# A change to a kernel

A Trainium2 kernel in raw Bass. Each change is traced through the code before it is run; then its result is given, and at the end why.

## The inputs

From the reference program:

~~~python
kernel_name = 'mk_hybrid_d4_jaxref_r8_8521d3'
~~~

The reference program's inputs, by name, type and shape:

~~~text
L0_attn_a_X: float32 [8, 512, 128]
L0_attn_a_Wq: float32 [128, 128]
L0_attn_a_Wv: float32 [128, 128]
L0_attn_a_q_norm_w: float32 [16, 8]
L0_attn_a_v_norm_w: float32 [16, 8]
L0_attn_b_Wq: float32 [128, 128]
L0_attn_b_Wk: float32 [128, 128]
L0_attn_b_Wv: float32 [128, 128]
L0_ffn_gate_w: float32 [8, 128]
L0_ffn_expert_bias: float32 [8]
L0_ffn_w_up: float32 [8, 512, 128]
L0_ffn_w_down: float32 [8, 128, 512]
L1_attn_a_Wqkv: float32 [128, 384]
L1_attn_a_bqkv: float32 [384]
L1_attn_a_Wout: float32 [128, 128]
L1_attn_a_bout: float32 [128]
L1_attn_b_Wk: float32 [128, 128]
L1_attn_b_Wq: float32 [128, 128]
L1_attn_b_Wv: float32 [128, 128]
L1_ffn_Wg: float32 [128, 8]
L1_ffn_bg: float32 [8]
L1_ffn_W1: float32 [8, 128, 512]
L1_ffn_b1: float32 [8, 512]
L1_ffn_W2: float32 [8, 512, 128]
L1_ffn_b2: float32 [8, 128]
L2_attn_a_Wq: float32 [128, 128]
L2_attn_a_bq: float32 [128]
L2_attn_a_Wk: float32 [128, 128]
L2_attn_a_bk: float32 [128]
L2_attn_a_Wv: float32 [128, 128]
L2_attn_a_bv: float32 [128]
L2_attn_a_Wo: float32 [128, 128]
L2_attn_a_bo: float32 [128]
L2_attn_b_w_qkv: float32 [128, 384]
L2_attn_b_w_proj: float32 [128, 128]
L2_attn_b_b_proj: float32 [128]
L2_attn_b_ln_gamma: float32 [128]
L2_attn_b_ln_beta: float32 [128]
L2_ffn_w_gate: float32 [352, 128]
L2_ffn_w_up: float32 [352, 128]
L2_ffn_w_down: float32 [128, 352]
L3_attn_a_qkv_w: float32 [384, 128]
L3_attn_a_qkv_b: float32 [384]
L3_attn_a_proj_w: float32 [128, 128]
L3_attn_a_proj_b: float32 [128]
L3_attn_b_w_norm_in: float32 [128]
L3_attn_b_w_norm_out: float32 [128]
L3_attn_b_router_w1: float32 [128, 64]
L3_attn_b_router_w2: float32 [64, 3]
L3_attn_b_router_b2: float32 [3]
L3_attn_b_ttt_w1: float32 [128, 32]
L3_attn_b_ttt_b1: float32 [32]
L3_attn_b_ttt_w2: float32 [32, 32]
L3_attn_b_ttt_b2: float32 [32]
L3_attn_b_lambdas: float32 [8]
L3_attn_b_slr_wq1: float32 [128, 32]
L3_attn_b_slr_wq2: float32 [128, 32]
L3_attn_b_slr_wk1: float32 [128, 32]
L3_attn_b_slr_wk2: float32 [128, 32]
L3_attn_b_slr_wv: float32 [128, 32]
L3_attn_b_slr_wo: float32 [32, 128]
L3_attn_b_slr_lam: float32 []
L3_attn_b_landmarks: float32 [64, 128]
L3_attn_b_mix_w: float32 [256, 128]
L3_attn_b_bus_compress: float32 [128, 128]
L3_attn_b_bus_expand: float32 [128, 128]
L3_attn_b_bus_publish: float32 [128, 128]
L3_ffn_w_gate: float32 [352, 128]
L3_ffn_w_up: float32 [352, 128]
L3_ffn_w_down: float32 [128, 352]
~~~

## The kernel

This version passes the check below. Parts that the changes do not touch are left out, as marked.

~~~python
import math
from contextlib import ExitStack
import numpy as np
import concourse.bass as bass
from concourse import mybir
FP32 = mybir.dt.float32
BF16 = mybir.dt.bfloat16
I32 = mybir.dt.int32
U32 = mybir.dt.uint32
ALU = mybir.AluOpType
ACT = mybir.ActivationFunctionType
AX = mybir.AxisListType
B, S, D = 8, 512, 128
P = 128
NT = B * S // P
TB = S // P
H, HD = 16, 8
# ... lines 18 to 32 left out
        self.sem, self.base, self.per = sem, PRIME, 0
# ... lines 34 to 39 left out
    def upto(self, n):
        return self.base + n
# ... lines 42 to 75 left out
        self.sem, self.count = core.ctx.enter_context(core.nc.semaphore(name)), 0
# ... lines 77 to 80 left out
SIGNALS = [
    "dve_step", "pool_step", "stats_ready", "rstd_ready", "norm_ready", "pool_norm_ready", "normT_in_psum", "normT_ready",
    "xT_ready", "proj_in_psum", "proj_read", "qv_ready", "scores_ready", "scores_read", "probs_kept", "spare_ready",
    "spare_read", "first_piece", "q_pieces_ready", "k_pieces_ready", "bias_added", "max_ready", "scoresT_ready",
    "probs_ready", "pv_ready", "pv_read", "pvT_ready", "pvT_read", "attn_ready", "attnT_in_psum", "attnT_ready", "out_ready",
    "out_read", "up_ready", "act_ready", "down_ready", "down_read", "gate_ready", "exp_ready", "quant_ready",
# ... lines 87 to 104 left out
def load_stage(core, dram):
# ... lines 106 to 150 left out
    dram_now = {name: src for name, src in dram.items() if name not in LATER}
    core.loads_pending = 16 * (len(dram_now) - 1)
    for name, src in dram_now.items():
        if name != "X":
            core.w[name] = core.sb(name, [P if n == 0 else x for n, x in enumerate(src.shape)])
    with nc.Block() as block:
        @block.sync
        def _(sp):
            sp.dma_start(core.X[:, :, :], token_view(dram["X"])).then_inc(done, 16)
            for name, src in dram_now.items():
                if name != "X":
                    dst = core.w[name][tuple(slice(0, x) for x in src.shape)]
                    sp.dma_start(dst, src).then_inc(core.loads, 16)
# ... lines 164 to 221 left out
def norm_stage(core, name):
    nc = core.nc
    with ExitStack() as ctx:
# ... lines 225 to 283 left out
        def _(act):
            for b in range(B):
                act.wait_ge(normT_in_psum.sem, normT_in_psum.upto(b + 1))
                act.activation(core.XNT[:, b * S:(b + 1) * S], ps[:, b % 4, :], ACT.Copy).then_inc(normT_ready.sem, 1)
# ... lines 288 to 290 left out
class RowNorm:
# ... lines 292 to 331 left out
    def read_transposes(self, act, b):
        act.wait_ge(self.T_in_psum.sem, self.T_in_psum.upto(b + 1))
        act.activation(self.core.XNT[:, b * S:(b + 1) * S], self.banks[b % len(self.banks)], ACT.Copy).then_inc(self.T_ready.sem, 1)
    def wait_T(self, eng, b):
        eng.wait_ge(self.T_ready.sem, self.T_ready.upto(b + 1))
    def end(self):
        self.core.end(1, self.sig)
Q_ROWS = ((0, 8, 24), (16, 40), (32,))
# ... lines 340 to 345 stand in the diff
    scale = 1.0 if grouped else 1.0 / math.sqrt(HD)
    causal = not grouped
    first_q = [P * k if causal else 0 for k in range(TB)]
    keys = [P * (q + 1) if causal else S for q in range(TB)]
    q_chunks = ((3,), (2,), (1, 0)) if causal else ((3,), (2,), (1,), (0,))
    k_chunks = ((0,), (1,), (2, 3)) if causal else ((0,), (1,), (2,), (3,))
    NC = len(k_chunks)
    L = 2 * NC
    QUADS = 4
    STEPS = QUADS * L
    ALL = B * STEPS
    width = [sum(S - first_q[k] for k in c) for c in k_chunks]
    RING = 3
    VW = HD + 1
# ... lines 360 to 362 left out
    with ExitStack() as ctx:
# ... lines 364 to 369 left out
        qs, ks = [[part[:, u * PAIRS * S:(u + 1) * PAIRS * S].rearrange("p (c s) -> p c s", s=S) for u in range(2)]
                  for part in room]
# ... lines 372 to 374 left out
        v1 = [x[:, :, 0:H * VW].rearrange("p t (h c) -> p t h c", c=VW) for x in v_row]
# ... lines 376 to 384 left out
        ao = sb("ao", [P, TB, D])
# ... lines 386 to 393 left out
        if grouped:
# ... lines 395 to 400 left out
        ps_x = psum("ps_x", [P, S])
        ps_xb = ps_x[:, :].bitcast(BF16)
        rows = RowNorm(core, sb, [ps_t[u][:, :] for u in range(2)])
        sig = core.begin(spare_ready=1, spare_read=1, first_piece=1, q_pieces_ready=1, k_pieces_ready=1, scores_ready=1, scores_read=1,
                         max_ready=1, scoresT_ready=1, probs_ready=1, probs_kept=1, pv_ready=1, pv_read=1,
                         bias_added=1, stats_ready=1, rstd_ready=1, out_ready=1, out_read=1, dve_step=1, pool_step=1, v_zeroed=2)
        (spare_ready, spare_read, first_piece, q_pieces_ready, k_pieces_ready, scores_ready, scores_read, max_ready, scoresT_ready,
         probs_ready, probs_kept, pv_ready, pv_read, bias_added, stats_ready, rstd_ready, out_ready, out_read,
# ... lines 409 to 412 left out
        if grouped:
# ... lines 414 to 416 left out
        def steps():
            for T in range(-2 * STEPS, ALL + L + 3):
                yield T, T // STEPS, T // L % QUADS, T % L
        def normed_at(T):
            n = (T + 2 * STEPS - L) // 2 + 1
            return n if T >= L - 2 * STEPS and T % 2 == 0 and n < B else None
        def spare_uses(b, g, l):
            if g == 0:
# ... lines 425 to 431 left out
                if l == 3 and 0 <= b - 1 < B:
                    yield "back", QUADS * b - 1
# ... lines 434 to 444 left out
            if g > 0 and l == 3 and 0 <= b < B:
                yield "back", QUADS * b + g - 1
            if g == 3 and l == 1 and 0 <= b + 1 < B:
                yield "max", 2 * (b + 1)
        use = {}
        for T, b, g, l in steps():
            for what in spare_uses(b, g, l):
                use[what] = len(use)
        def in_spare(eng, what, n):
            eng.wait_ge(spare_ready.sem, spare_ready.upto(use[what, n] + 1))
# ... lines 455 to 457 left out
        def split(eng, ch, n, a, k):
            t0, t1 = turn[a][0][:, :], turn[a][1][:, :]
            p0, p1, p2 = [x[:, :] for x in piece[a]]
            whole = rope is not None or grouped
            if k == 0 and rope is not None:
                eng.wait_ge(spare_read.sem, spare_read.upto(use["qk"[a] + "_swapped", n] + 1))
                ch.link(eng.tensor_tensor(t0, t0, t1, ALU.add))
            if k == 1:
                if grouped:
                    eng.wait_ge(regrouped[a], 64 * (n + 1))
                elif rope is None:
                    eng.wait_ge(spare_read.sem, spare_read.upto(use["qk"[a], n] + 1))
# ... lines 470 to 482 left out
        def _(sp):
            def store_pieces(n, a):
# ... lines 485 to 488 left out
                for part, rows in zip(piece[a], (Q_ROWS, K_ROWS)[a]):
                    for r in rows:
                        sp.dma_start(stack[a, :, r:r + HD].rearrange("b r c s -> b (r c) s"), part[:, :]).then_inc(pieces_stored[a].sem, 16)
            def place_stack(n, half):
                for a in range(2):
                    sp.wait_ge(pieces_stored[a].sem, pieces_stored[a].after(PLACES * (n + 1)))
                if n >= 2:
                    sp.wait_ge(scoresT_ready.sem, scoresT_ready.upto((n - 2) * STEPS + (2 * half + 2) * L))
                for a, dst in enumerate((qs[n % 2], ks[n % 2])):
                    for hh in range(2):
                        sp.dma_start(dst[64 * hh:64 * hh + STACK, 4 * half:4 * half + 4, :],
                                     stack[a, 2 * hh + half]).then_inc(stack_ready[half].sem, 16)
            def place_max(n):
                b, half = n // 2, n % 2
                sp.wait_ge(spare_read.sem, spare_read.upto(use["max", n] + 1))
# ... lines 504 to 506 left out
            def regroup(n, a):
                sp.wait_ge(spare_read.sem, spare_read.upto(use["qk"[a], n] + 1))
# ... lines 509 to 518 left out
            for T, b, g, l in steps():
                if g == 0 and l == 0 and 0 <= b + 1 < B:
                    place_stack(b + 1, 1)
                if grouped and g == 0 and 0 <= b + 2 < B and l in (1, 3):
                    regroup(b + 2, l // 2)
                if T == -L:
# ... lines 525 to 536 left out
        def _(pe):
# ... lines 538 to 555 left out
            def scores(n):
                b, g, l = n // STEPS, n // L % QUADS, n % L
                c, p = l // 2, l % 2
                j = 2 * g + p
                if n >= 1:
                    pe.wait_ge(scores_read.sem, scores_read.upto(2 * n - 1))
                if l == 0 and g % 2 == 0:
                    pe.wait_ge(stack_ready[g // 2].sem, stack_ready[g // 2].after(4 * (b + 1)))
                off = 0
                ps = [ps_s[(2 * n + hh) % RING] for hh in range(2)]
                for qt in q_chunks[c]:
                    for hh in range(2):
                        r = slice(64 * hh, 64 * hh + STACK)
                        mm = pe.matmul(ps[hh][:, off:off + keys[qt]], qs[b % 2][r, j, qt * P:(qt + 1) * P],
                                       ks[b % 2][r, j, 0:keys[qt]], start=True, stop=not causal, skip_group_check=True)
                    if causal:
                        for h in range(2):
                            for hh in range(2):
                                r = slice(64 * hh, 64 * hh + 64)
                                mm = pe.matmul(ps[hh][:, off + P * qt:off + P * (qt + 1)], core.half_ident[r, h, :],
                                               core.half_qk[r, h, :], start=False, stop=(h == 1), skip_group_check=True)
                    off += keys[qt]
                mm.then_inc(scores_ready.sem, 1)
            def values(n):
                G, c = n // NC, n % NC
                b, g = G // QUADS, G % QUADS
# ... lines 582 to 584 left out
                if c == 0:
                    pe.wait_ge(pv_read.sem, pv_read.upto(G))
                    if g == 0:
                        pe.wait_ge(spare_read.sem, spare_read.upto(use["v", b] + 1))
# ... lines 589 to 598 left out
            def spare(what, n):
                pe.wait_ge(spare_read.sem, spare_read.upto(use[what, n]))
                if what == "q":
                    rows.wait_T(pe, n)
                if what in ("q", "q_swapped", "k", "k_swapped"):
                    k = ("q", "q_swapped", "k", "k_swapped").index(what) if rope is not None else "qk".index(what)
                    mm = pe.matmul(ps_x[:, :], w[:, k * P:(k + 1) * P], core.XNT[:, n * S:(n + 1) * S], start=True, stop=True)
                elif what == "v":
                    k = 4 if rope is not None else 2
                    for t in range(TB):
                        mm = pe.matmul(ps_x[:, t * P:(t + 1) * P], core.XNT[:, n * S + t * P:n * S + (t + 1) * P],
# ... lines 610 to 615 left out
                elif what == "back":
                    pe.wait_ge(pv_read.sem, pv_read.upto(n + 1))
                    for t in range(TB):
                        mm = pe.transpose(ps_x[:, t * P:(t + 1) * P], oT[:, t * P:(t + 1) * P], core.identf[:, :])
                elif what == "attnT":
                    for t in range(TB):
                        mm = pe.transpose(ps_x[:, t * P:(t + 1) * P], ao[:, t, :], core.identf[:, :])
                else:
                    for t in range(TB):
                        mm = pe.matmul(ps_x[:, t * P:(t + 1) * P], aoT[:, t * P:(t + 1) * P], wo[:, :], start=True, stop=True)
                mm.then_inc(spare_ready.sem, 1)
            rows.transposes(pe, 0)
            for T, b, g, l in steps():
                if normed_at(T) is not None:
                    rows.transposes(pe, normed_at(T))
                if T == 0:
                    pe.wait_ge(v_zeroed.sem, v_zeroed.upto(2))
# ... lines 633 to 641 stand in the diff
                    spare(what, n)
        @block.scalar
        def _(act):
            def exponentials(T, b, g, l):
                c, p = l // 2, l % 2
                n = T // 2
                act.wait_ge(scoresT_ready.sem, scoresT_ready.upto(T + 1))
# ... lines 649 to 653 left out
            def read_group(G):
                act.wait_ge(pv_ready.sem, pv_ready.upto(NC * (G + 1)))
                if G > 0:
                    in_spare(act, "back", G - 1)
                act.activation(oT[:, :], ps_v[:, :], ACT.Copy).then_inc(pv_read.sem, 1)
            def read_projection(what, n):
                a = "qk".index(what)
                in_spare(act, what, n)
                if grouped:
                    if n >= 1:
                        act.wait_ge(flat_stored, 16 * (2 * n - 1 + a))
                    act.activation(flat[a][:, :], ps_x[:, :], ACT.Copy).then_inc(spare_read.sem, 1)
                else:
# ... lines 667 to 672 stand in the diff
                if normed_at(T) is not None:
                    rows.normalise(act, normed_at(T))
                    rows.read_transposes(act, normed_at(T))
                if T == -STEPS:
                    act.wait_ge(v_zeroed.sem, v_zeroed.upto(2))
                if 0 <= T < ALL:
                    exponentials(T, b, g, l)
                if g == 0 and rope is None and 0 <= b + 2 < B and l in (0, 2):
                    read_projection("qk"[l // 2], b + 2)
                if g == 1 and l == 0 and projected and 0 <= b - 1 < B:
                    in_spare(act, "attnT", b - 1)
                    act.activation(aoT[:, :], ps_x[:, :], ACT.Copy).then_inc(spare_read.sem, 1)
                if g == 1 and l == 3 and 0 <= b < B or g == 3 and l == 2 and 0 <= b + 1 < B:
                    n = 2 * b + 1 if g == 1 else 2 * (b + 1)
                    in_spare(act, "max", n)
                    if n >= 1:
                        act.wait_ge(max_placed[(n - 1) % 2].sem, max_placed[(n - 1) % 2].after(2 * ((n - 1) // 2 + 1)))
                    act.activation(mT[:, :], ps_xb[0:24, 0:S], ACT.Copy).then_inc(spare_read.sem, 1)
                if l == 2 and 0 <= QUADS * b + g - 1 < QUADS * B:
                    read_group(QUADS * b + g - 1)
                if g == 1 and l == 5 and v_bias is None and 0 <= b + 1 < B:
                    n = b + 1
# ... lines 695 to 709 stand in the diff
            rows.roots(pool, 1)
            for u in range(2):
                pool.memset(v_row[u][:, :, :], 1.0).then_inc(v_zeroed.sem, 1)
            ch = Chain(pool_step, pool, 0)
            def keep(T, b, g, l):
                c, p = l // 2, l % 2
                pool.wait_ge(probs_ready.sem, probs_ready.upto(2 * T + 2))
# ... lines 717 to 729 left out
            def finish_output(n):
                x = (core.XN if grouped else core.X)[:, n * TB:(n + 1) * TB, :]
                if normed or grouped:
                    pool.wait_ge(out_ready.sem, out_ready.upto(n + 1))
                else:
                    pool.wait_ge(spare_read.sem, spare_read.upto(use["out", n] + 1))
# ... lines 736 to 738 left out
                pool.tensor_tensor(x, x, y[:, :, :], ALU.add).then_inc(out_read.sem, 1)
# ... lines 740 to 760 left out
        def _(dve):
            ch = Chain(dve_step, dve, 0)
            def maxima(n):
                b, g, l = n // STEPS, n // L % QUADS, n % L
# ... lines 765 to 773 left out
            def split_maxima(n):
                b, half = n // 2, n % 2
                dve.wait_ge(scores_read.sem, scores_read.upto(2 * (b * STEPS + (2 * half + 2) * L)))
                if n >= 1:
                    in_spare(dve, "max", n - 1)
                src = negm[:, :, :, 4 * half:4 * half + 4]
                for k in range(3):
                    place = m_piece[:, :, :, k, :]
                    e = dve.tensor_copy(place, src)
# ... lines 783 to 786 left out
                    dst = (m_rest, m_tmp)[k][:, :, :, :]
                    ch.link(dve.tensor_tensor(dst, src, place, ALU.subtract))
                    src = dst
            def rotate(what, n):
# ... lines 791 to 794 left out
                dve.scalar_tensor_tensor(turn[a][k][:, :], ps_x[:, :], qk_bias[:, 2 * a + k:2 * a + k + 1], rope[:, k, :],
                                         ALU.add, ALU.mult).then_inc(spare_read.sem, 1)
            def subtract_first(what, n):
# ... lines 798 to 801 left out
                dve.tensor_tensor(turn[a][1][:, :], ps_x[:, :], piece[a][0][:, :], ALU.subtract).then_inc(spare_read.sem, 1)
            def weighted(G):
                in_spare(dve, "back", G)
                pv = ps_x[:, :].rearrange("p (t h c) -> p t h c", t=TB, c=32)
                if eps:
                    ch.link(dve.tensor_scalar(den[:, :, :], pv[:, :, :, HD], eps, None, ALU.add))
                    ch.link(dve.reciprocal(rec[:, :, :], den[:, :, :]))
                else:
                    ch.link(dve.reciprocal(rec[:, :, :], pv[:, :, :, HD]))
                r = rec[:, :, :].rearrange("p t (h a) -> p t h a", a=1).broadcast_to([P, TB, 4, HD])
                c = G % QUADS * 32
                if projected and c == 0 and G > 0:
# ... lines 814 to 829 stand in the diff
                if n >= 1:
                    dve.wait_ge(out_read.sem, out_read.upto(n))
                if not normed:
                    dve.tensor_tensor(y[:, :, :], po, bo[:, :].rearrange("p (a d) -> p a d", a=1).broadcast_to([P, TB, D]),
                                      ALU.add).then_inc(spare_read.sem, 1)
                    return
                dve.wait_ge(bias_added.sem, bias_added.upto(n + 1))
                dve.tensor_tensor(y[:, :, :], core.XN[:, n * TB:(n + 1) * TB, :], po, ALU.add).then_inc(spare_read.sem, 1)
                dve.wait_ge(spare_read.sem, spare_read.upto(use["out", n] + 1))
# ... lines 839 to 845 left out
            def normalise(n):
# ... lines 847 to 849 left out
                e.then_inc(out_ready.sem, 1)
# ... lines 851 to 853 left out
            for T, b, g, l in steps():
                if 0 <= T + 3 * L < ALL:
                    maxima(T + 3 * L)
                if l == 4 and 0 <= QUADS * b + g - 1 < QUADS * B:
                    weighted(QUADS * b + g - 1)
                if g == 0 and 0 <= b + 2 < B:
                    if rope is not None and l in (0, 1, 2, 5):
                        rotate({0: "q", 1: "q_swapped", 2: "k", 5: "k_swapped"}[l], b + 2)
                    if rope is None and not grouped and l in (0, 2):
                        subtract_first("qk"[l // 2], b + 2)
                if T == -2 * STEPS + L:
                    for k in range(6):
                        split(dve, ch, 0, 1, k)
                if normed_at(T) is not None:
# ... lines 868 to 875 stand in the diff
                    add_output(b - 1)
                if g == 1 and l == 5 and v_bias is not None and 0 <= b + 1 < B:
                    n = b + 1
                    in_spare(dve, "v", n)
                    if n >= 2:
                        dve.wait_ge(pv_ready.sem, pv_ready.upto((n - 1) * QUADS * NC))
                    dve.tensor_tensor(v1[n % 2][:, :, :, 0:HD], ps_x[:, :].rearrange("p (t h d) -> p t h d", t=TB, d=HD),
                                      v_bias[:, :].rearrange("p (a h d) -> p a h d", a=1, d=HD).broadcast_to([P, TB, H, HD]),
                                      ALU.add).then_inc(spare_read.sem, 1)
                if g == 2 and l == L - 1 and 0 <= b + 1 < B:
# ... lines 886 to 891 left out
    spare_ready.per = spare_read.per = len(use)
# ... lines 893 to 897 left out
    first_piece.per = 2 * B * (rope is None and not grouped)
    pv_ready.per, pv_read.per = B * QUADS * NC, B * QUADS
    bias_added.per = B * normed
    stats_ready.per = rstd_ready.per = B * normed
    out_ready.per = B * (normed or grouped)
    out_read.per = B
# ... lines 904 to 910 left out
def batch_norm_stage(core, name):
    nc = core.nc
    with ExitStack() as ctx:
# ... lines 914 to 927 left out
        sig = core.begin(dve_step=12, stats_ready=1, out_ready=1, sum_ready=1, rstd_ready=1)
        dve_step, stats_ready, out_ready, sum_ready, rstd_ready = sig
# ... lines 930 to 932 left out
        def _(dve):
            dve.memset(average[:, :], 1.0 / P).then_inc(made, 1)
            with dve.Fori(0, B) as i:
# ... lines 936 to 945 left out
                dve.wait_ge(out_ready.sem, out_ready.at(i, 1))
# ... lines 947 to 961 left out
        def _(pe):
            pe.wait_ge(made, 1)
            with pe.Fori(0, B) as i:
                pe.wait_ge(stats_ready.sem, stats_ready.at(i, 1))
                pe.matmul(ps[:, :], average[:, :], both[:, :], start=True, stop=True).then_inc(out_ready.sem, 1)
    core.end(B, sig)
def single_head_attention_stage(core, name, w):
    nc = core.nc
    scale = 1.0 / math.sqrt(D)
    with ExitStack() as ctx:
# ... lines 972 to 988 left out
        sig = core.begin(dve_step=1, qT_in_psum=B + 1, qT_ready=B + 1, tokens_in_psum=B, v_ready=B, scores_ready=B * TB,
                         max_ready=B * TB, probs_ready=B * TB, pvT_ready=B * TB, pvT_read=B * TB, out_ready=B, out_read=B, out_added=B)
        (dve_step, qT_in_psum, qT_ready, v_in_psum, v_ready, scores_ready, max_ready, probs_ready,
         probsT_in_psum, probsT_ready, out_ready, out_read, out_added) = sig
# ... lines 993 to 998 left out
        def _(pe):
# ... lines 1000 to 1010 left out
            def scores(b, qt):
                m, n = b * TB + qt, P * (qt + 1)
                if qt == 0:
                    pe.wait_ge(qT_ready.sem, qT_ready.upto(b + 2))
                if m >= 2:
                    pe.wait_ge(probs_ready.sem, probs_ready.upto(m - 1))
                pe.matmul(ps_s[m % 2][:, 0:n], qT[b % 2][:, qt * P:n], core.XNT[:, b * S:b * S + n], start=True, stop=False,
                          skip_group_check=True)
                pe.matmul(ps_s[m % 2][:, qt * P:n], core.identb[:, :], core.mask_qk[:, :], start=False, stop=True,
                          skip_group_check=True).then_inc(scores_ready.sem, 1)
# ... lines 1021 to 1028 left out
            def attend(b, qt):
                pe.wait_ge(probsT_ready.sem, probsT_ready.upto(b * TB + qt + 1))
                if qt == 0:
                    pe.wait_ge(v_ready.sem, v_ready.upto(b + 1))
                    if b >= 1:
                        pe.wait_ge(out_read.sem, out_read.upto(b))
# ... lines 1035 to 1037 left out
                if qt == TB - 1:
                    mm.then_inc(out_ready.sem, 1)
            pe.matmul(ps_q[:, 0:D], w[:, 0:D], w[:, D:2 * D], start=True, stop=True).then_inc(qT_in_psum.sem, 1)
            for i, qt in steps():
                if 0 <= i < B:
                    scores(i, qt)
# ... lines 1044 to 1055 left out
        def _(act):
            def exponentials(b, qt):
# ... lines 1058 to 1061 left out
                if b >= 3 and qt == 0:
                    act.wait_ge(out_read.sem, out_read.upto(b - 2))
# ... lines 1064 to 1066 left out
            act.activation(wqk[:, :], ps_q[:, 0:D], ACT.Copy, scale=scale).then_inc(qT_ready.sem, 1)
            for i, qt in steps():
# ... lines 1069 to 1072 left out
                if 0 <= i + 1 < B and qt == 2:
# ... lines 1074 to 1076 left out
                    act.activation(qT[(i + 1) % 2][:, :], ps_q[:, :], ACT.Copy).then_inc(qT_ready.sem, 1)
                if 0 <= i + 1 < B and qt == 3:
                    act.wait_ge(v_in_psum.sem, v_in_psum.upto(i + 2))
                    if i >= 2:
                        act.wait_ge(out_ready.sem, out_ready.upto(i - 1))
                    act.activation(v[(i + 1) % 3][:, :, :], ps_v[:, :].rearrange("p (t d) -> p t d", t=TB), ACT.Copy).then_inc(v_ready.sem, 1)
# ... lines 1083 to 1085 left out
        def _(pool):
            for i in range(-2, B + 2):
                if 0 <= i + 2 < B:
                    rows.roots(pool, i + 2)
                if 0 <= i - 2 < B:
                    b = i - 2
                    pool.wait_ge(out_read.sem, out_read.upto(b + 1))
# ... lines 1093 to 1095 left out
        def _(dve):
# ... lines 1097 to 1102 left out
            def read_probs(b, qt):
                n = P * (qt + 1)
                dve.wait_ge(probsT_in_psum.sem, probsT_in_psum.upto(b * TB + qt + 1))
                if b >= 2:
                    dve.wait_ge(out_ready.sem, out_ready.upto(b - 1))
                dve.tensor_copy(ET[b % 2][:, qt, 0:n], ps_e[(b * TB + qt) % 2][:, 0:n]).then_inc(probsT_ready.sem, 1)
            def divide(b):
                ch.link(dve.reciprocal(rec[:, b % 2, :], total[:, b % 3, :]))
                dve.wait_ge(out_ready.sem, out_ready.upto(b + 1))
# ... lines 1112 to 1114 left out
                dve.tensor_tensor(y[b % 2][:, :, :], ps_o[:, :].rearrange("p (t d) -> p t d", t=TB), r, ALU.mult).then_inc(out_read.sem, 1)
# ... lines 1116 to 1130 left out
def linear_attention_stage(core, name, w, masks, v_scale):
    nc = core.nc
    ROWS, WAVES = 4, 4
    ALL = B * WAVES
    with ExitStack() as ctx:
# ... lines 1136 to 1153 left out
        ps_x = psum("ps_x", [P, S])
        ps_o = psum("ps_o", [P, S])
        ps_s = psum("ps_s", [P, ROWS, S])
        sig = core.begin(dve_step=1, v_zeroed=1, tokens_in_psum=1, squares_ready=1, sums_ready=1, roots_ready=1, v_ready=1,
                         qT_in_psum=1, qT_ready=1, kT_ready=1, state_in_psum=1, state_ready=1, scores_ready=1,
                         scores_copied=1, upper_kept=1, lower_kept=1, pv_ready=1, oT_ready=1, back_in_psum=1, out_ready=1, out_added=1)
        (dve_step, v_zeroed, tokens_in_psum, squares_ready, sums_ready, roots_ready, v_ready, qT_in_psum, qT_ready, kT_ready,
         state_in_psum, state_ready, scores_ready, scores_copied, upper_kept, lower_kept, pv_ready, oT_ready, back_in_psum,
         out_ready, out_added) = sig
# ... lines 1163 to 1168 left out
        def _(pe):
# ... lines 1170 to 1175 left out
            def queries(b):
                if b >= 1:
                    pe.wait_ge(state_ready.sem, state_ready.upto(b))
                if b >= 2:
                    pe.wait_ge(out_ready.sem, out_ready.upto(b - 1))
                pe.matmul(ps_x[:, :], w[:, 0:D], core.XNT[:, b * S:(b + 1) * S], start=True, stop=True).then_inc(qT_in_psum.sem, 1)
            def states(b):
                pe.wait_ge(qT_ready.sem, qT_ready.upto(b + 1))
                pe.wait_ge(v_ready.sem, v_ready.upto(b + 1))
                for t in range(1, TB):
                    for k in range(t):
                        mm = pe.matmul(ps_x[:, t * P:(t + 1) * P], core.XN[:, b * TB + k, :],
# ... lines 1188 to 1194 left out
            def scores(W):
                b, n = W // WAVES, W % WAVES
                if W >= 1:
                    pe.wait_ge(upper_kept.sem, upper_kept.upto(W))
                    pe.wait_ge(scores_copied.sem, scores_copied.upto(W))
                if n == 0:
                    pe.wait_ge(qT_ready.sem, qT_ready.upto(b + 1))
                pe.wait_ge(kT_ready.sem, kT_ready.upto(W + 1))
                for t in range(TB):
                    for c in range(ROWS):
                        r = slice(32 * c, 32 * c + 32)
                        mm = pe.matmul(ps_s[:, c, t * P:(t + 1) * P], kT[b % 2][r, n, t * P:(t + 1) * P],
                                       qT[b % 2][r, t * P:(t + 1) * P], start=True, stop=True)
                mm.then_inc(scores_ready.sem, 1)
# ... lines 1209 to 1220 left out
            def back(b):
# ... lines 1222 to 1224 left out
                else:
                    pe.wait_ge(out_ready.sem, out_ready.upto(b))
                for t in range(TB):
                    tr = pe.transpose(ps_x[:, t * P:(t + 1) * P], oT[:, t * P:(t + 1) * P], core.identf[:, :])
# ... lines 1229 to 1232 left out
            scores(0)
            for W in range(ALL):
                b, n = W // WAVES, W % WAVES
                if W + 1 < ALL:
                    scores(W + 1)
                if n == 0 and b + 1 < B:
                    tokens(b + 1)
                if n == 0 and b >= 1:
                    back(b - 1)
# ... lines 1242 to 1248 left out
            back(B - 1)
# ... lines 1250 to 1257 left out
        def _(act):
# ... lines 1259 to 1266 left out
            def read_queries(b):
                act.wait_ge(qT_in_psum.sem, qT_in_psum.upto(b + 1))
                act.activation(qT[b % 2][:, :], ps_x[:, :], ACT.Copy).then_inc(qT_ready.sem, 1)
            def copy_scores(W):
# ... lines 1271 to 1273 left out
                act.activation(A[W % 2][:, 2:4, :], ps_s[:, 2:4, :], ACT.Copy).then_inc(scores_copied.sem, 1)
            def read_output(b):
                act.wait_ge(pv_ready.sem, pv_ready.upto((b + 1) * WAVES))
                act.activation(oT[:, :], ps_o[:, :], ACT.Copy, scale=v_scale).then_inc(oT_ready.sem, 1)
# ... lines 1278 to 1295 left out
        def _(pool):
# ... lines 1297 to 1308 left out
            def add(b):
                x = core.X[:, b * TB:(b + 1) * TB, :]
                pool.wait_ge(out_ready.sem, out_ready.upto(b + 1))
# ... lines 1312 to 1326 left out
        def _(dve):
# ... lines 1328 to 1339 left out
            def scale_v(b):
                for t in range(TB):
                    src = ps_p[:, t, D:2 * D].rearrange("p (c n e) -> p n c e", c=ROWS, n=WAVES)
                    r = rstd[b % 2][:, t, H:2 * H].rearrange("p (c n a) -> p n c a", c=ROWS, a=1).broadcast_to([P, WAVES, ROWS, HD])
                    e = dve.tensor_tensor(v_heads(b % 2, t), src, r, ALU.mult)
                e.then_inc(v_ready.sem, 1)
            def mask_state(b):
                dve.wait_ge(state_in_psum.sem, state_in_psum.upto(b + 1))
                dve.tensor_tensor(state[b % 2][:, :, :], ps_x[:, P:].rearrange("p (t d) -> p t d", d=D),
# ... lines 1349 to 1358 left out
            def scale_output(b):
# ... lines 1360 to 1363 left out
                dve.tensor_tensor(y[:, :, :].rearrange("p t (h e) -> p t h e", e=HD),
                                  ps_x[:, :].rearrange("p (t h e) -> p t h e", t=TB, e=HD), r, ALU.mult).then_inc(out_ready.sem, 1)
# ... lines 1366 to 1390 left out
    for s in (tokens_in_psum, squares_ready, sums_ready, roots_ready, v_ready, qT_in_psum, qT_ready, state_in_psum, state_ready,
              oT_ready, back_in_psum, out_ready, out_added):
        s.per = B
    core.end(1, sig)
def batch_attention_stage(core, name, w, bias, wo, bo):
# ... lines 1396 to 1402 left out
    with ExitStack() as ctx:
# ... lines 1404 to 1429 left out
        sig = core.begin(dve_step=1, pool_step=1, stats_ready=TURNS, rstd_ready=TURNS, shifted_ready=TURNS, norm_ready=TURNS,
# ... lines 1431 to 1433 left out
                         attnT_in_psum=2 * TURNS, attnT_ready=2 * TURNS, out_ready=2 * TURNS, out_read=2 * TURNS, out_added=TURNS)
        (dve_step, pool_step, stats_ready, rstd_ready, shift_ready, norm_ready, xT_in_psum, xT_ready, weight_ready, bias_ready, proj_in_psum,
         first_read, proj_read, bias_added, pool_scores_ready, scores_ready, probs_ready, weighted_ready, pool_weighted_ready, pv_ready, attn_ready,
         attnT_in_psum, attnT_ready, out_ready, out_read, out_added) = sig
# ... lines 1438 to 1442 left out
        def turned(x, ops, b_in, out, swap):
            src = b_in.rearrange("p (a h d) -> p a h d", a=1, d=HD).broadcast_to([P, B, 2 * H, HD])
# ... lines 1445 to 1467 left out
        def _(pe):
# ... lines 1469 to 1517 left out
            def out_products(i):
                for n in range(2):
                    pe.wait_ge(attnT_ready.sem, attnT_ready.upto(2 * i + n + 1))
                    if i >= 1:
                        pe.wait_ge(out_read.sem, out_read.upto(2 * (i - 1) + n + 1))
                    for b in range(HALF):
                        mm = pe.matmul(ps_o[n][:, b, :], attT[:, HALF * n + b, :], wo[:, :], start=True, stop=True)
                    mm.then_inc(out_ready.sem, 1)
# ... lines 1526 to 1536 left out
        def _(act):
# ... lines 1538 to 1543 left out
            def read_tokens(i):
                if i >= 2:
                    act.wait_ge(proj_in_psum.sem, proj_in_psum.upto(B * (i - 1)))
                for n in range(2):
                    act.wait_ge(xT_in_psum.sem, xT_in_psum.upto(2 * i + n + 1))
                    act.activation(xT[i % 2][:, HALF * n:HALF * (n + 1), :], ps_t[n][:, :, :], ACT.Copy).then_inc(xT_ready.sem, 1)
            def read_projections(i):
# ... lines 1551 to 1553 left out
                for b in range(B):
                    act.wait_ge(proj_in_psum.sem, proj_in_psum.upto(B * i + b + 1))
                    act.activation(qkv[i % 2][:, b, :], ps_p[b % 2][:, :], ACT.Copy).then_inc(proj_read.sem, 1)
# ... lines 1557 to 1560 left out
            def read_att(i):
                if i >= 1:
                    act.wait_ge(out_ready.sem, out_ready.upto(2 * i))
                for n in range(2):
                    act.wait_ge(attnT_in_psum.sem, attnT_in_psum.upto(2 * i + n + 1))
                    act.activation(attT[:, HALF * n:HALF * (n + 1), :], ps_t[n][:, :, :], ACT.Copy).then_inc(attnT_ready.sem, 1)
            act.activation(turned_w[:, :, 2 * D:3 * D], w[:, 2 * D:3 * D].rearrange("p (a n) -> p a n", a=1).broadcast_to([P, B, D]),
                           ACT.Copy).then_inc(weight_ready.sem, 1)
# ... lines 1569 to 1641 left out
        def _(dve):
# ... lines 1643 to 1660 left out
            def scores(i):
                for b in range(B - 1):
                    if i >= 1 and b in (0, HALF):
                        dve.wait_ge(bias_added.sem, bias_added.upto(2 * (i - 1) + b // HALF + 1))
                    p = scores_of(dve, i, b)
                ch.link(p)
                for b in range(B):
                    if b == POOL_Q:
                        dve.wait_ge(pool_scores_ready.sem, pool_scores_ready.upto(i + 1))
                    p = dve.tensor_reduce(sc[:, b, :, :].rearrange("p h c -> p c h")[:, 0:b + 1, :],
                                          product(b), AX.X, ALU.add)
                ch.link(p)
                ch.link(dve.tensor_reduce(top[:, :, :], sc[:, :, :, :], AX.X, ALU.max))
                if i >= 2:
                    dve.wait_ge(pool_weighted_ready.sem, pool_weighted_ready.upto(i - 1))
                dve.tensor_tensor(e[i % 2][:, :, :, :], sc[:, :, :, :],
                                  top[:, :, :].rearrange("p b (h a) -> p b h a", a=1).broadcast_to([P, B, H, B]),
                                  ALU.subtract).then_inc(scores_ready.sem, 1)
# ... lines 1679 to 1699 left out
            def add_output(i):
                dve.wait_ge(out_added.sem, out_added.upto(i + 1))
                for n in range(2):
                    dve.wait_ge(out_ready.sem, out_ready.upto(2 * i + n + 1))
                    x = turn_of(core.X, i)[:, HALF * n:HALF * (n + 1), :]
                    dve.tensor_tensor(x, x, ps_o[n][:, :, :], ALU.add).then_inc(out_read.sem, 1)
# ... lines 1706 to 1732 left out
def mixer_stage(core, name, w, meanT):
# ... lines 1734 to 1737 left out
    ALL = NT
    with ExitStack() as ctx:
# ... lines 1740 to 1784 left out
        ps_x = psum("ps_x", [P, S])
# ... lines 1786 to 1802 left out
        def _(pe):
# ... lines 1804 to 1819 left out
            def scores(n):
                b, qt = n // TB, n % TB
                if n < 2:
                    pe.wait_ge(normT_ready.sem, normT_ready.upto(B))
                    pe.wait_ge(qkv_ready.sem, qkv_ready.upto(1 if n == 0 else B))
                else:
                    pe.wait_ge(probs_ready.sem, probs_ready.upto(n - 1))
                for a in range(2):
                    rows = slice(DH * a, DH * a + DH)
                    mm = pe.matmul(ps_s[:, 2 * (n % 2) + a, :], qT[rows, b, qt * P:(qt + 1) * P], kT[rows, b, :], start=True, stop=True)
                mm.then_inc(scores_ready.sem, 1)
# ... lines 1831 to 1849 left out
            def slr(b):
                pe.wait_ge(context_ready.sem, context_ready.upto(b + 1))
                pe.matmul(ps_x[:, :], w["l3b_wo"][:, :], ctxT[:, :], start=True, stop=True).then_inc(slr_in_psum.sem, 1)
# ... lines 1853 to 1874 left out
            def route_logits():
                pe.wait_ge(silu_ready.sem, silu_ready.upto(1))
                pe.matmul(ps_x[0:B, 0:NR], hidden[:, :], w["l3b_r2"][0:SLOTS, :], start=True, stop=True).then_inc(route_in_psum.sem, 1)
# ... lines 1878 to 1881 left out
            def route_arc():
                pe.wait_ge(landT_ready.sem, landT_ready.upto(1))
                pe.matmul(ps_x[:, 0:B], w["l3b_land"][0:SLOTS, :], landT[:, :], start=True, stop=True).then_inc(route_in_psum.sem, 1)
# ... lines 1885 to 1915 left out
        def _(act):
# ... lines 1917 to 1920 left out
            def read_projections(b):
# ... lines 1922 to 1924 left out
                act.activation(v[:, b, :, :], ps_e[:, b % 2, :, 0:DH], ACT.Copy).then_inc(qkv_ready.sem, 1)
# ... lines 1926 to 1934 left out
            def read_weights(n):
# ... lines 1936 to 1939 left out
                act.activation(wtT[b % 2][:, :, qt * P:(qt + 1) * P], ps_e[:, n % 2, :, :], ACT.Copy).then_inc(attnT_ready.sem, 1)
            def read_context(b):
# ... lines 1942 to 1946 left out
                act.activation(ctxT[:, :], ps_x[:, :], ACT.Copy, scale=weight[:, b:b + 1]).then_inc(context_ready.sem, 1)
# ... lines 1948 to 1952 left out
            def read_mean(b):
                act.wait_ge(mean_in_psum.sem, mean_in_psum.upto(b + 1))
                act.activation(meanT[:, b:b + 1], ps_x[:, 0:1], ACT.Copy).then_inc(mean_ready.sem, 1)
            def route_hidden():
                act.wait_ge(route_in_psum.sem, route_in_psum.upto(1))
                act.activation(hidden[:, :], ps_x[0:SLOTS, 0:B], ACT.Silu, scale=1.0 / S).then_inc(silu_ready.sem, 1)
# ... lines 1959 to 1972 left out
            for n in range(ALL + 2 * TB):
# ... lines 1974 to 1976 left out
                if n == 5:
                    act.wait_ge(route_in_psum.sem, route_in_psum.upto(3))
                    act.activation(landT[:, :], ps_o[0:SLOTS, 0, 0:B], ACT.Copy).then_inc(landT_ready.sem, 1)
                    act.activation(weight[:, :], ps_o[:, 1, 0:B], ACT.Copy).then_inc(weight_ready.sem, 1)
                if n == 6:
                    act.wait_ge(route_in_psum.sem, route_in_psum.upto(4))
                    act.activation(arcT[:, :], ps_x[:, 0:B], ACT.Copy).then_inc(arc_ready.sem, 1)
# ... lines 1984 to 2156 left out
def bus_stage(core, name, w, meanT):
    nc = core.nc
    with ExitStack() as ctx:
# ... lines 2160 to 2165 left out
        ps_p = ctx.enter_context(nc.psum_tensor(f"{name}_ps_p", [P, B], FP32))
# ... lines 2167 to 2191 left out
def routed_experts_stage(core, name, w, bias, up, down, top2=False, b1=None, b2=None):
    nc = core.nc
    NE, NC = 8, 4
    K = 2 if top2 else 1
    HALVES, HT = 2, NT // 2
# ... lines 2197 to 2199 left out
    ALL, RING = HALVES * HG, 3
    TILES = B // HALVES
    with ExitStack() as ctx:
# ... lines 2203 to 2219 left out
        upto = sb("upto", [P, HALVES, NE, NE])
# ... lines 2221 to 2237 left out
        back = [[sb(f"back{h}_{k}", [P, HT, D]) for k in range(K)] for h in range(HALVES)]
# ... lines 2239 to 2412 left out
        def _(dve):
# ... lines 2414 to 2512 left out
            def combine(b):
# ... lines 2514 to 2516 left out
                part = [back[h][k][:, (b - h * TILES) * TB:(b - h * TILES + 1) * TB, :] for k in range(K)]
# ... lines 2518 to 2578 left out
def expert_weights_stage(core, layer):
    with core.nc.Block() as block:
        @block.sync
        def _(sp):
            for name, room in ((f"{layer}_up", core.room_up), (f"{layer}_down", core.room_down)):
                core.w[name] = room
                src = core.dram[name]
                sp.dma_start(room[tuple(slice(0, x) for x in src.shape)], src).then_inc(core.loads2, 16)
# ... lines 2587 to 2656 left out
def quantized_ffn_stage(core, name):
# ... lines 2658 to 2660 left out
    ALL = NT // T2
    NX, NH = T2 * D // BLOCK, T2 * HID // BLOCK
    W = T2 * P
    MAGIC = 0.75 * 2.0 ** 23
    with ExitStack() as ctx:
# ... lines 2666 to 2684 left out
        ps_x = psum("ps_x", [P, W])
# ... lines 2686 to 2723 left out
        def _(dve):
# ... lines 2725 to 2744 left out
            def add(u):
                x = core.X[:, u * T2:(u + 1) * T2, :]
                dve.wait_ge(out_ready.sem, out_ready.upto(u + 1))
                dve.tensor_tensor(x, x, ps_o[:, :, :], ALU.add).then_inc(out_read.sem, 1)
# ... lines 2749 to 2761 left out
        def _(pe):
# ... lines 2763 to 2788 left out
            def output_products(u):
                pe.wait_ge(quantT_ready.sem, quantT_ready.upto(2 * (u + 1)))
                if u >= 1:
                    pe.wait_ge(out_read.sem, out_read.upto(u))
# ... lines 2793 to 2796 left out
                mm.then_inc(out_ready.sem, 1)
# ... lines 2798 to 2808 left out
        def _(act):
            def read_xT(u):
# ... lines 2811 to 2813 left out
                act.activation(xT[u % 2][:, :], ps_x[:, :], ACT.Copy).then_inc(xT_ready.sem, 1)
# ... lines 2815 to 2818 left out
            def read_hT(u):
                act.wait_ge(quantT_in_psum.sem, quantT_in_psum.upto(2 * u + 1))
                if u >= 2:
                    act.wait_ge(out_ready.sem, out_ready.upto(u - 1))
                act.activation(hT[u % 2][:, 0:2, :], ps_h[:, 0, :].rearrange("p (c s) -> p c s", s=W),
                               ACT.Copy).then_inc(quantT_ready.sem, 1)
                act.wait_ge(quantT_in_psum.sem, quantT_in_psum.upto(2 * u + 2))
                lo, hi = CHUNKS[2]
                act.activation(hT[u % 2][0:hi - lo, 2, :], ps_h[0:hi - lo, 1, 0:W], ACT.Copy).then_inc(quantT_ready.sem, 1)
# ... lines 2828 to 2983 left out
def kernel(**inputs):
# ... lines 2985 to 2988 left out
    for name, x in lay_out({k: np.asarray(v) for k, v in inputs.items()}).items():
        arrays[f"in_{name}"] = x
        dram[name] = nc.dram_tensor(f"in_{name}", x.shape, FP32, kind="ExternalInput").ap()
# ... lines 2992 to 2995 left out
~~~

## The check

Each version is built for the chip and then run in the instruction-level simulator with its race detector on. The run must end, and the outputs must be finite and agree with the reference within bounds. A version can fail by a data race, a semaphore race, a deadlock, NaN or inf, wrong values, a read of memory that it has not written, or a refusal by the build. The simulator fills memory that was never written with NaN and refuses most reads of bytes that still belong to an earlier tile. The race detector takes semaphore waits and drains, with what follows from them, as order. Queue order serves between TensorE's matmuls and transposes, except in the row-tile case below; on another engine it does not order a compute instruction's write after an earlier compute instruction's read, whatever the distance. It also counts as data races, when nothing orders them, two engines on one PSUM bank and 32-partition quadrant, reads included; two matmuls from different row tiles of one tiling mode into one bank and quadrant; and two Pool instructions in which different Q7 cores both read or both write the same 16 partitions, the cores being counted from each operand's start partition. A wait on an engine's compute instruction covers its earlier compute instructions. Most reads of SBUF or PSUM bytes last written under another tensor's name are refused, padding included.

## Change 1, to the kernel above

~~~diff
--- before.py
+++ after.py
@@ -340,6 +340,7 @@
 K_ROWS = ((0, 16, 32), (8, 40), (24,))
 STACK = 48
 M_ROW = 48
+UNGROUP = (0, 3, 6, 7, 10, 12, 14, 16)
 def heads_attention_stage(core, name, w, wo=None, bo=None, qk_bias=None, v_bias=None, rope=None, eps=0.0,
                           out_norm=None, grouped=False):
     nc = core.nc
@@ -633,9 +634,8 @@
                     rows.wait_T(pe, B - 1)
                 if 0 <= T < ALL:
                     scoresT(T, b, g, l)
-                if T % 2 == 0 and 0 <= T + 3 * L < ALL:
+                if 0 <= T + 3 * L < ALL:
                     scores(T + 3 * L)
-                    scores(T + 3 * L + 1)
                 if T % 2 == 1 and 0 <= T - 3 < ALL:
                     values((T - 3) // 2)
                 for what, n in spare_uses(b, g, l):
@@ -667,6 +667,12 @@
                     if n >= 1:
                         act.wait_ge(pieces_stored[a].sem, pieces_stored[a].after(PLACES * n))
                     act.activation(piece[a][0][:, :], ps_x[:, :], ACT.Copy).then_inc(first_piece.sem, 1)
+            def read_grouped_values(n, j):
+                for i in range(4):
+                    src = ps_x[32 * i:32 * i + 32, :].rearrange("p (t k j d) -> p k t j d", t=4, k=4, j=4)[:, :, :, j, :]
+                    a = act.activation(v1[n % 2][32 * j:32 * j + 32, :, i::4, 0:HD], src, ACT.Copy)
+                if j == 3:
+                    a.then_inc(spare_read.sem, 1)
             rows.normalise(act, 0)
             rows.read_transposes(act, 0)
             for T, b, g, l in steps():
@@ -695,15 +701,11 @@
                     in_spare(act, "v", n)
                     if n >= 2:
                         act.wait_ge(pv_ready.sem, pv_ready.upto((n - 1) * QUADS * NC))
-                    if grouped:
-                        for i in range(4):
-                            for j in range(4):
-                                src = ps_x[32 * i:32 * i + 32, :].rearrange("p (t k j d) -> p k t j d", t=4, k=4, j=4)[:, :, :, j, :]
-                                dst = v1[n % 2][32 * j:32 * j + 32, :, i::4, 0:HD]
-                                a = act.activation(dst, src, ACT.Copy)
-                    else:
-                        a = act.activation(v1[n % 2][:, :, :, 0:HD], ps_x[:, :].rearrange("p (t h d) -> p t h d", t=TB, d=HD), ACT.Copy)
-                    a.then_inc(spare_read.sem, 1)
+                    if not grouped:
+                        act.activation(v1[n % 2][:, :, :, 0:HD], ps_x[:, :].rearrange("p (t h d) -> p t h d", t=TB, d=HD),
+                                       ACT.Copy).then_inc(spare_read.sem, 1)
+                if grouped and 0 <= b + 1 < B and 0 <= g * L + l - (L + 5) < 4:
+                    read_grouped_values(b + 1, g * L + l - (L + 5))
         @block.gpsimd
         def _(pool):
             rows.roots(pool, 0)
@@ -814,16 +816,18 @@
                     in_spare(dve, "attnT", G // QUADS - 1)
                 dve.tensor_tensor(ao[:, :, c:c + 32].rearrange("p t (h d) -> p t h d", d=HD),
                                   pv[:, :, :, 0:HD], r, ALU.mult).then_inc(spare_read.sem, 1)
-            def ungroup(n):
-                dve.wait_ge(spare_read.sem, spare_read.upto(use["back", QUADS * n + 3] + 1))
-                if n >= 1:
-                    dve.wait_ge(out_read.sem, out_read.upto(n))
-                for i in range(4):
-                    for j in range(4):
-                        src = ao[:, :, :].rearrange("p k (t i d) -> p t k i d", t=4, i=4)[32 * j:32 * j + 32, :, :, i, :]
-                        dst = y[:, :, :].rearrange("p t (k j d) -> p t k j d", k=4, j=4)[32 * i:32 * i + 32, :, :, j, :]
-                        e = dve.tensor_copy(dst, src)
-                e.then_inc(out_ready.sem, 1)
+            def ungroup(n, part):
+                if part == 0:
+                    dve.wait_ge(spare_read.sem, spare_read.upto(use["back", QUADS * n + 3] + 1))
+                    if n >= 1:
+                        dve.wait_ge(out_read.sem, out_read.upto(n))
+                for k in range(UNGROUP[part], UNGROUP[part + 1]):
+                    i, j = k // 4, k % 4
+                    src = ao[:, :, :].rearrange("p k (t i d) -> p t k i d", t=4, i=4)[32 * j:32 * j + 32, :, :, i, :]
+                    dst = y[:, :, :].rearrange("p t (k j d) -> p t k j d", k=4, j=4)[32 * i:32 * i + 32, :, :, j, :]
+                    e = dve.tensor_copy(dst, src)
+                if part == len(UNGROUP) - 2:
+                    e.then_inc(out_ready.sem, 1)
             def add_output(n):
                 in_spare(dve, "out", n)
                 po = ps_x[:, :].rearrange("p (t d) -> p t d", t=TB)
@@ -868,8 +872,8 @@
                     rows.shifts(dve, normed_at(T))
                     if normed_at(T) + 1 < B:
                         rows.statistics(dve, ch, normed_at(T) + 1)
-                if g == 0 and l == 5 and grouped and 0 <= b - 1 < B:
-                    ungroup(b - 1)
+                if grouped and 0 <= b - 1 < B and 0 <= g * L + l - 5 < len(UNGROUP) - 1:
+                    ungroup(b - 1, g * L + l - 5)
                 if g == 0 and l == L - 1 and 0 <= b < B:
                     split_maxima(2 * b + 1)
                 if g == 1 and l == 2 and projected and 0 <= b - 1 < B:
~~~

### Trace

1. The hunks in order.
 - Constant `UNGROUP = (0, 3, 6, 7, 10, 12, 14, 16)`: eight bounds, seven parts.
 - PE loop: `scores(T + 3 * L)` is issued on every step instead of two per even step. It touches `ps_s`, `scores_ready`, `scores_read`.
 - ACT: new `read_grouped_values(n, j)`, four copies from `ps_x` to `v1[n % 2]`, with `spare_read` incremented only at j == 3.
 - ACT loop: the sixteen grouped copies go. The `in_spare` and `pv_ready` waits stay at g == 1, l == 5, and a call follows on four successive steps.
 - DVE: `ungroup(n, part)` copies `ao` to `y` in seven parts. Its waits sit in part 0 and the `out_ready` increment in the last part.
 - DVE loop: `ungroup` is called where `0 <= g * L + l - 5 < len(UNGROUP) - 1`.

2. Constants. With `grouped`, `causal` is false, so `k_chunks` has four entries: NC = 4, L = 8, STEPS = 4 * 8 = 32, ALL = 8 * 32 = 256. Causal gives NC = 3, L = 6, STEPS = 24, ALL = 192.

3. The scores hunk. Is any score lost or issued twice? T runs from -2 * STEPS. The first T with T + 3L >= 0 is -24 (grouped), n = 0; the last is T = 231, n = 255. Each n occurs once and in order. The ring `ps_s[(2 * n + hh) % RING]` has three tiles. Score n waits `scores_read.upto(2 * n - 1)`, so for n = 1 one read is required and for n = 2 three. That wait is unchanged and depends on n, not on T.

4. Can the later issue of odd scores close a cycle with the DVE? `maxima(T + 3 * L)` at DVE step T now needs PE step T, where formerly an odd score came from step T - 1. PE issues the score after `scoresT(T)` but before step T's `spare`. One way to a cycle is a spare use at even step T - 1 whose predecessor is read by the DVE at odd step T or later. The printed uses are "back" issued at l == 3 with `weighted` at l == 4, and "max" issued at g == 3, l == 1 with its ACT read at l == 2. Those follow issue in time and do not close a cycle: the "back" issue at l == 3 is odd, and the score for DVE step 4 comes from PE step 4, whose `scoresT` does not need "back". The g == 0 uses are in left-out lines, so that part stays open.
 `split_maxima(2 * b + 1)` at g == 0, l == 7 waits for 2 * (32b + 32) reads, scores through 32b + 31. PE issues that one at T = 32b + 7, before that step's spare uses. That closes.

5. The value hunk. The offsets are g * 8 + l - 13 = 0..3: (g, l) = (1,5), (1,6), (1,7), (2,0). For n = 0, b = -1 and T = -19..-16. For n = 7, b = 6 and T = 205..208. All lie inside the loop. At offset 0 the call stands after `in_spare(act, "v", n)` and the `pv_ready` wait in the same step, so both cover all later copies on the ACT queue.
 One `v` use formerly gave one increment, and still does, at j == 3 on i == 3. A wait on it covers the earlier ACT copies. `ps_x` stays held until g == 2, l == 0, and the next printed use after it is "back" at g == 2, l == 3. Could another `spare_read` increment from ACT slip between? The grouped `read_projection` is at g == 0, and the "max" read at g == 1, l == 3 is before. `read_group` at l == 2 comes afterwards. `aoT` needs `projected`. The count order holds among the printed uses.
 Operands: partition starts 32 * i and 32 * j, 32 partitions each, PSUM source and SBUF destination, the same slices as before. That is legal for ScalarE.

6. The ungroup parts. The slices of k are 0-2, 3-5, 6, 7-9, 10-11, 12-13 and 14-15: sixteen in all, each (i, j) once. Each part is non-empty, so `e` is defined. The increment condition `part == len(UNGROUP) - 2` means part 6.

7. Is `ao` overwritten before part 6 reads it? The parts run at offsets 5..11, which are (0,5), (0,6), (0,7), (1,0), (1,1), (1,2), (1,3). `weighted(4 * b)` comes at (1,4), one step later. It passes `ch.link(dve.reciprocal(...))` before writing `ao`. The Trainium skill's VectorE page says the drain does not make same-engine dependences safe, so the order must come from a semaphore wait or an explicit drain. Chain's body is left out, but if the link waits on `dve_step`, that wait covers the earlier copies. No contradiction appears here. For reads of `ao`, part 0 waits `use["back", QUADS * n + 3] + 1`, which covers later parts too. For `y`, part 0 waits `out_read.upto(n)`.

8. Do all seven parts run for the last batch? The loop is `for T in range(-2 * STEPS, ALL + L + 3)`, so grouped gives a last T of 256 + 8 + 2 = 266.
 - Batch n = 0: b = 1, T = 37..43, all present.
 - Batch n = 3: b = 4, T = 133..139, all present.
 - Batch n = 7: b = 8, T = 261..267 needed. T = 266 gives b = 8, g = 33 % 4 = 1, l = 2, so g * L + l - 5 = 5, part 5. Part 6 needs T = 267, which the range does not produce.
 So copies k = 14 and 15 and `e.then_inc(out_ready.sem, 1)` are never emitted for n = 7.

9. Could another line supply the missing part? The DVE loop header `for T, b, g, l in steps():` uses that same generator. The only printed calls of `ungroup` are the one in the loop. Left-out lines are unchanged by the diff, and the old signature took one argument, so an old call there would not fit the new one. The old call sat at g == 0, l == 5, T = 261 for n = 7, inside the range. Nothing printed adds the part.

10. Who waits for it? In `finish_output(n)`, `if normed or grouped: pool.wait_ge(out_ready.sem, out_ready.upto(n + 1))`. For n = 7 this is base + 8. Increments come from n = 0..6 only, which gives base + 7. `out_ready.per = B * (normed or grouped)` is likewise 8. The step of the call to `finish_output` is left out, but the last batch needs its residual added to reach the result, so the passing version makes that call. The Pool queue then waits for ever and the Block cannot finish.

11. Does something fail earlier? Pool now waits for `out_ready` up to (1,3) rather than (0,5). If its call stood well before that step, a cycle could come already in batch 0, which would again be a hang. The missing increment is independent of the schedule. The missing copies would also give wrong values in `y`, but the Pool wait stands in front of the read of `y`, so they are not reached.

12. Weighing. The value split and the single-score issue hold on the printed lines. The certain fault is the last grouped batch: the loop ends at T = 266, part 6 needs T = 267, and the Pool waits for an eighth `out_ready` that never comes. The forecast is a deadlock, provided the kernel runs a grouped stage, as its dedicated branches indicate.

Verdict before the run: it deadlocks (chance of passing: 4 in 100).

### Result

The version deadlocked.

~~~text
DeadlockException: Deadlock detected!
simulate(): machine quiescent with 6 timeline(s) still parked — deadlock:
  Core 0: PL waits for PE, PE waits for PL.
  The program has branches, so an instruction said to be still to come may never run.
  Core 0: PL is stuck at I-13912 (TensorTensor, kernel.py:741): out_ready (Sem131) is 23 and must be >= 24. PE I-15354 (Matmult, kernel.py:970) would add 1, but comes 5 instructions after I-15249, where PE is stuck; 88 more instructions would add to it.
  Core 0: PE is stuck at I-15249 (EventSemaphore, just after kernel.py:620): barrier_Pool_Activation_PE_DVE_SP_release (Sem97) is 0 and must be >= 1. PL I-15256 (EventSemaphore) would add 4, but comes 4 instructions after I-13912, where PL is stuck; 24 more instructions would add to it.
  Core 0: ACT is stuck at I-15247 (EventSemaphore, just after kernel.py:658): barrier_Pool_Activation_PE_DVE_SP_release (Sem97) is 0 and must be >= 1. PL I-15256 (EventSemaphore) would add 4, but comes 4 instructions after I-13912, where PL is stuck; 24 more instructions would add to it.
  Core 0: SP is stuck at I-15253 (EventSemaphore, just after kernel.py:506): barrier_Pool_Activation_PE_DVE_SP_release (Sem97) is 0 and must be >= 1. PL I-15256 (EventSemaphore) would add 4, but comes 4 instructions after I-13912, where PL is stuck; 24 more instructions would add to it.
  ... the rest is left out
~~~

## Trying a fix

Step 8 found it: for n = 7, part 6 needs T = 267. PL's `out_ready` at 23 instead of 24 is the missing eighth increment; PE, ACT and SP are parked at the closing barrier. Starting the parts at l == 4 fits all seven in.

~~~diff
--- before.py
+++ after.py
@@ -873,6 +873,6 @@
                     if normed_at(T) + 1 < B:
                         rows.statistics(dve, ch, normed_at(T) + 1)
-                if grouped and 0 <= b - 1 < B and 0 <= g * L + l - 5 < len(UNGROUP) - 1:
-                    ungroup(b - 1, g * L + l - 5)
+                if grouped and 0 <= b - 1 < B and 0 <= g * L + l - 4 < len(UNGROUP) - 1:
+                    ungroup(b - 1, g * L + l - 4)
                 if g == 0 and l == L - 1 and 0 <= b < B:
                     split_maxima(2 * b + 1)
~~~

The last batch now uses T = 260..266, so part 6 copies its slices and raises `out_ready`. Part 0 follows `weighted(4 * b - 1)` in the same DVE step and still waits for that read of "back". The last part precedes `weighted(4 * b)` by two steps. The remaining risk is the change's other hunks: the g == 0 spare uses are left out, but seven batches passed their `out_ready` counts. A race hidden by the hang is possible. Chance of passing: 88 in 100.

The patched version passed the check.

The pass confirms that `ungroup` now completes for the last batch, and that neither the earlier start nor the change's other hunks trip the check; no run tested a hunk alone, and the patched version was not run on a chip. The patch cures the fault and keeps seven parts. Part 0 now stands in the same step as `weighted` at l == 4, where it came one step later before the patch. The try calls the g == 0 spare uses left out; that is only partly so, for the use "back" at g == 0, l == 3 is printed. A longer `steps()` range or fewer parts were other places to mend.

## Why change 1 failed

The deciding rule is the code's loop bound against its part count: for b = B, the step T of the last part must fall inside `range(-2 * STEPS, ALL + L + 3)`. Before the change, the sixteen copies and their increment stood in one step, (0,5), T = 261 for the last batch, five steps inside the end. A chip would hang too (not run): the increment is absent from the program, and the Trainium skill's page on debugging hangs lists unsatisfiable semaphore waits as a cause.

The trace in hindsight. The forecast was right. Step 8 decided it, and step 10 carried it to the Pool wait.

Step 7 overstates its source: "the drain does not make same-engine dependences safe". The VectorE page says this of a read after a write; the `ao` case is a write after reads, for which the check's own rule denies queue order.

Step 4 says that the g == 0 spare uses are in left-out lines. One of them is printed: `yield "back", QUADS * b - 1` at l == 3. The open part is also wider than g == 0 alone, since the lines that issue "v" and "max" with an odd n are not printed either.

Steps 4, 7, 10 and 11 leaned on left-out lines: some of the spare uses, Chain's body and the place of the `finish_output` call. Seven increments reached before the hang rule out step 11's early cycle in batch 0. The patched version keeps the single-score issue and the value split, so the check accepts both; it also accepts the `ao` reuse after the last part at (1,2). It does not test reuse after a last part at (1,3).

To carry over. When work at one loop step is spread over several later steps of a software pipeline, compute the last batch's final step against the end of the range. Do so above all where that final part carries the only semaphore increment.
